# A change to a kernel

A Trainium2 kernel in raw Bass for eight cores. Each change is traced through the code before it is run; then its result is given, and at the end why.

## The inputs

From the reference program:

~~~python
kernel_name = 'mk_seq_preln_d1_jaxref_1024_a62dc0'
~~~

The reference program's inputs, by name, type and shape, before any split over the cores:

~~~text
L0_attn_x: float32 [8, 2048, 1024]
L0_attn_W_charge: float32 [1, 1024]
L0_attn_b_charge: float32 [1]
L0_attn_W_shell: float32 [64, 1024]
L0_attn_b_shell: float32 [64]
L0_attn_omega: float32 [32, 64]
L0_attn_rff_bias: float32 [32]
L0_attn_W_combine: float32 [64, 320]
L0_attn_W_v: float32 [1024, 1024]
L0_attn_b_v: float32 [1024]
L0_attn_W_out: float32 [1024, 1024]
L0_attn_b_out: float32 [1024]
L0_attn_log_temp: float32 []
L0_ffn_gate_w: float32 [16, 1024]
L0_ffn_expert_bias: float32 [16]
L0_ffn_w1: float32 [16, 512, 1024]
L0_ffn_b1: float32 [16, 512]
L0_ffn_w2: float32 [16, 1024, 512]
L0_ffn_b2: float32 [16, 1024]
L0_ffn_w3: float32 [16, 512, 1024]
L0_ffn_b3: float32 [16, 512]
L0_ffn_sw1: float32 [1024, 1024]
L0_ffn_sb1: float32 [1024]
L0_ffn_sw2: float32 [1024, 1024]
L0_ffn_sb2: float32 [1024]
L0_ffn_sw3: float32 [1024, 1024]
L0_ffn_sb3: float32 [1024]
~~~

## The kernel

This version passes the check below. Parts that the changes do not touch are left out, as marked.

~~~python
import math
import numpy as np
import ml_dtypes
import concourse.bass as bass
import concourse.mybir as mybir
from concourse.bass_utils import run_bass_kernel_spmd
F32 = mybir.dt.float32
BF16 = mybir.dt.bfloat16
AF = mybir.ActivationFunctionType
ALU = mybir.AluOpType
AX = mybir.AxisListType
I32 = mybir.dt.int32
N = 2048
D = 1024
NTT = 16
NDC = 8
DFF = 512
NE = 16
FDFF = 1024
RFF_SCALE = math.sqrt(2.0 / 64.0) * math.sqrt(math.exp(-0.5))
MAGS = [math.sqrt(abs((-1.0) ** m / math.factorial(m)) + 1e-10) for m in range(5)]
TWO_PI = 2.0 * math.pi
C1 = 6.28125
C2 = TWO_PI - C1
PI_LO = float(np.nextafter(np.float32(np.pi), np.float32(0.0)))
DECAY = 0.03
BIGC = 12582912.0
CONSTVALS = [1e-5, 1.0, math.pi / 2, -0.5, -1.0, 0.5, 0.0, 0.1, BIGC, -BIGC, 0.0, 0.0]
SMALL = [("sq", 1024), ("gate", 128), ("om", 128), ("wc", 192), ("bv", 8)]
BIASES = [("sq", 1), ("rff", 1), ("lt", 1), ("ebias", 16), ("b1", 64), ("b3", 64), ("sb1", 8), ("sb3", 8)]
NSMALL, NBIAS = sum(n for _, n in SMALL), sum(n for _, n in BIASES)
def column_of(table):
    at, out = 0, {}
    for nm, n in table:
        out[nm] = slice(at, at + n)
        at += n
    return out
SMALL_AT, BIAS_AT = column_of(SMALL), column_of(BIASES)
WEIGHT_SHAPES = {
# ... lines 40 to 45 left out
SB = 320
TB = 256
NOV = (2 * N - 1) // TB
NBLK = NE + NOV
NTILE = 3 * NE + 2 * NOV
NSLOT = NTILE * 128
OVER = NE * 384
PRECAST = (1, 3, 5, 7)
UNUSED = 4.0 * N
ROUTE_ROW = [
# ... lines 56 to 65 left out
    def __init__(self, sem, known):
        self.sem = sem
        self.known = known
        self.at = {}
        self.n = 0
    def tick(self, *name):
        self.n += 1
        self.at[name] = self.n
        return self.sem, 1
    def of(self, *name):
        return self.sem, self.known.get(name, 1)
    def last(self):
        return self.sem, max(self.n, 1)
def program(known):
    nc = bass.Bass("TRN2", target_bir_lowering=False)
    x_in = nc.dram_tensor("x_in", [N, D], F32, kind="ExternalInput").ap()
    out = nc.dram_tensor("out", [N, D], F32, kind="ExternalOutput").ap()
    W = {k: nc.dram_tensor(k, shp, F32, kind="ExternalInput").ap() for k, shp in WEIGHT_SHAPES.items()}
    w13_bf = nc.dram_tensor("w13_bf", [max(1, len(PRECAST)), 128, 8192], BF16, kind="Internal").ap()
    w2_bf = nc.dram_tensor("w2_bf", [max(1, len(PRECAST)), 128, 4096], BF16, kind="Internal").ap()
    hs_dr = nc.dram_tensor("hs_dr", [2, 128, 8192], BF16, kind="Internal").ap()
    sw13_bf = nc.dram_tensor("sw13_bf", [2, 128, 8192], BF16, kind="Internal").ap()
    ln2_dr = nc.dram_tensor("ln2_dr", [N, D], BF16, kind="Internal").ap()
    y_dr = nc.dram_tensor("y_dr", [2 * N, D], F32, kind="Internal").ap()
# ... lines 90 to 92 left out
    cv = np.tile(np.array(CONSTVALS, np.float32)[None, :], (128, 1))
# ... lines 94 to 99 left out
    route_np = np.concatenate([np.tile(row[None, :], (128, 1)), p_], axis=1)
# ... lines 101 to 103 left out
    A = nc.alloc_sbuf_tensor
# ... lines 105 to 108 left out
    hbuf = A("hbuf", [128, 8192], BF16)
    scr8 = A("scr8", [128, 2048], F32)
    pPT = A("pPT", [128, 2048], BF16)
    stage = [A("stage0", [128, 1024], BF16), A("stage1", [128, 1024], BF16)]
# ... lines 113 to 115 left out
    idf = A("idf", [128, 128], F32)
# ... lines 117 to 133 left out
    gatew = scr8[:, 512:768]
# ... lines 135 to 148 left out
    NR = sum(len(v) for _, v in ROUTE_ROW)
# ... lines 150 to 158 left out
    sidx = keepi[:, k0 + 110:k0 + 110 + NTILE]
    flag_f = rtmp[:, 0:NTILE]
    widx = keepi[:, k0 + 188:k0 + 188 + NOV]
    bo1 = keepf[:, k0 + 204:k0 + 264]
    bo3 = keepf[:, k0 + 264:k0 + 324]
    onehot = keepf[0:16, k0 + 324:k0 + 324 + NOV]
    token_f = keepf[:, k0 + 340:k0 + 340 + NTILE]
    at_place = [warena[:, 16384 + i * 1024: 17408 + i * 1024] for i in range(2)]
    at_tile = [warena[:, 18432:19680], pPT[:, 0:1248]]
    b1nat = s1a[0:16, 0:512]
    b3nat = s1c[0:16, 0:512]
    b2bf = pPT[0:16, 1024:2048]
    xg = [(stage[0][:, :], stage[1][:, :], pPT[:, 0:1024]), (pPT[:, 1024:2048], hbuf[:, 3840:4864])]
    xT = [hbuf[:, 0:2560], fmB[:, 12288:14336]]
    hT = [hbuf[:, 2560:3840], fmB[:, 14336:15360]]
    bsil = [s1a[:, 0:SB], s1c[:, 0:SB], hbuf[:, 4864:5504].bitcast(F32), hbuf[:, 5504:6144].bitcast(F32)]
    W13 = [warena[:, 8192:16384], fmA[:, 0:8192]]
    W2 = [warena[:, 16384:20480], fmA[:, 8192:12288]]
    W13o, W2o = fmB[:, 0:8192], fmB[:, 8192:12288]
    SW2 = warena[:, 8192:16384]
    SHARED_AT = (8192, 0)
    ybuf = [warena[:, i * 2048:(i + 1) * 2048].bitcast(F32) for i in range(4)]
    yall = fmA[:, :].bitcast(F32)
    ssil = [hbuf[:, 4096:5120].bitcast(F32), hbuf[:, 5120:6144].bitcast(F32)]
    gatewT = scr8[:, 1024:2048].bitcast(BF16)
# ... lines 184 to 186 left out
    P = nc.alloc_psum_tensor
    psA = P("psA", [128, 512], F32)
    psB = P("psB", [128, 512], F32)
    psG = P("psG", [128, 512], F32)
    psH = P("psH", [128, 512], F32)
    psC = P("psC", [128, 512], F32)
    psD = P("psD", [128, 512], F32)
    psE_f = P("psE", [128, 512], F32)
    psE, psG_b = psE_f[:, :].bitcast(BF16), psG[:, :].bitcast(BF16)
    psF = P("psF", [128, 512], F32)
    pe = Done(nc.alloc_semaphore("pe_done"), known.get("pe", {}))
    act = Done(nc.alloc_semaphore("act_done"), known.get("act", {}))
    dve = Done(nc.alloc_semaphore("dve_done"), known.get("dve", {}))
    pool = Done(nc.alloc_semaphore("pool_done"), known.get("pool", {}))
    sem = {}
    def landed(name):
        if name not in sem:
            sem[name] = nc.alloc_semaphore("landed_" + name)
        return sem[name]
    def lnT(dc, c0, c1):
        return fmA[:, dc * N + c0: dc * N + c1]
    def hbanks(k):
        return (psA, psB) if k == 0 else (psD, psH)
    def block_tokens(b):
        return SB if b % 2 == 0 else TB
    def block_rows(b):
        return (128, 128, 64) if b % 2 == 0 else (128, 128)
    def block_tile(b, i):
        return 3 * (b // 2) + i if b % 2 == 0 else 3 * NE + 2 * (b // 2) + i
    def hidden_bank(b, fc, w):
        return (psA, psB, psG)[(8 * b + 2 * fc + w) % 3]
    out_turn = {}
# ... lines 219 to 221 left out
    out_key = list(out_turn)
    def block_weights(b):
        x = b // 2
        return (W13[x % 2], W2[x % 2]) if b % 2 == 0 else (W13o, W2o)
    def weights_landed(kind, b):
        x = b // 2
        if b % 2:
            return landed(kind + "_over"), 16 * (x + 1)
        if x in PRECAST:
            return landed(f"{kind}_fetched"), 16 * (PRECAST.index(x) + 1)
        return landed(f"{kind}_cast{x % 2}"), 16 * (len([y for y in range(x % 2, x, 2) if y not in PRECAST]) + 1)
    def ybanks(ts):
        return (psC, psD) if ts % 2 == 0 else (psF, psH)
    wv_nat, wo_t = warena[:, 0:8192], warena[:, 8192:16384]
# ... lines 236 to 247 left out
    def tp(k, c):
        at = 4096 + c % 2 * 1536 + k * 512
        return hbuf[:, at:at + 512]
    def wvo(dc):
        return fmB[:, 12288 + dc * 1024: 13312 + dc * 1024] if dc < 4 else warena[:, 12288 + dc * 1024: 13312 + dc * 1024]
    def vpp(kt):
        return fmB[:, kt * 1024:(kt + 1) * 1024] if kt < 12 else warena[:, kt * 1024 - 8192: kt * 1024 - 7168]
    def probsT(c, kt):
        at = (14336, 0, 8192, 0 if kt < 8 else 12288)[c] + kt * 512
        return warena[:, at:at + 512]
# ... lines 258 to 260 left out
    def ln_stage(ln, tt):
        return stage[tt % 2][:, :] if ln == 1 else ln2_ring[tt % 7]
    def ln1_bank(tt):
        return psE if tt % 2 == 0 else psG_b
# ... lines 265 to 269 left out
    def pair(*key):
        return (psC, psD) if pair_turn[key] % 2 == 0 else (psF, psH)
    def pair_freed(*key):
        kind, i = pair_key[pair_turn[key] - 2]
        return act.of("wvev1", i) if kind == "w" else dve.of("beff1") if kind == "b" else \
            act.of("vev1", i) if kind == "v" else dve.of("x1b", i)
    def rows_beside(tt):
        c, r = divmod(tt, 4)
        tiles = (r, 4 + r) if c == 0 else (8 + r,) if c == 1 else (12 + r,) if c == 2 else ()
        return [(qi, b) for qi in tiles for b in range(qi // 4 + 1)]
    def keys_beside(tt):
        c, r = divmod(tt, 4)
        return [(c - 1, c * r + i) for i in range(c)]
# ... lines 283 to 297 left out
    def score_bank(*key):
        return (psA, psB)[score_turn[key] % 2]
    def score_freed(*key):
        n = score_turn[key] - 2
        if n < 0:
            return dve.of("t2", 4 + n)
        kind, a, b = score_key[n]
        return dve.of("rmx", a, b) if kind == "r" else act.of("exp", a, b) if kind == "t" else act.of("mxe", a)
    def den_bank(qi):
        return psG if qi < 4 or qi % 2 == 0 else psB
    def den_freed(qi):
        return dve.of("gev", gates_after(qi - 3)[-1]) if qi >= 4 and gates_after(qi - 3) else             dve.of("rden", qi - 1 if qi <= 4 else qi - 2)
    def gates_after(qi):
        return [tt - 1 for tt in turned_after(qi) if tt >= 1]
    def turned_after(qi):
        return [qi - 3] if 3 <= qi < 8 else [5, 6] if qi == 8 else [qi - 2] if qi > 8 else []
    def gpsimd_program(e):
        e.wait_ge(*dve.of("ones"))
        e.affine_select(idbf[:, :], ones1[:, :], [[1, 128]], ALU.is_equal, 0.0,
                        channel_multiplier=-1).then_inc(*pool.tick("idbf"))
        e.dma_start(out=bout_row, in_=W["L0_attn_b_out"][None, :]).then_inc(landed("bo"), 16)
        for g in range(8):
# ... lines 320 to 324 left out
        def pieces(ap):
            return ap.rearrange("p (a b) -> p a b", b=2048)
        def expert_hidden(x):
            return W["w13"][x * 128:(x + 1) * 128, :]
        def expert_output(x):
            return W["w2"][x * 128:(x + 1) * 128, :]
        def cast_hidden(x):
            e.dma_start(out=pieces(W13[x % 2]), in_=pieces(expert_hidden(x))).then_inc(landed(f"w13_cast{x % 2}"), 16)
        def cast_output(x):
            e.dma_start(out=pieces(W2[x % 2]), in_=pieces(expert_output(x))).then_inc(landed(f"w2_cast{x % 2}"), 16)
        def cast_shared(half):
            at = SHARED_AT[half]
            e.dma_start(out=pieces(warena[:, at:at + 8192]), in_=pieces(W["sw13"][half])
                        ).then_inc(landed(f"sw13_{half}"), 16)
        for i, x in enumerate(PRECAST):
            e.dma_start(out=pieces(w13_bf[i]), in_=pieces(expert_hidden(x))).then_inc(landed(f"cw13_{x}"), 16)
# ... lines 341 to 346 left out
        assert NE * 128 == N
        def gather_x(b):
            for i, n in enumerate(block_rows(b)):
                c = block_tile(b, i)
                e.indirect_dma_start(out=xg[b % 2][i][0:n, :], out_offset=None, in_=ln2_dr,
                                     in_offset=bass.IndirectOffsetOnAxis(ap=gidx[0:n, c:c + 1], axis=0),
                                     bounds_check=lim_x, oob_is_err=False).then_inc(landed(f"xg{b % 2}"), 16)
        def gather_hidden(j):
            e.indirect_dma_start(out=W13o, out_offset=None, in_=W["w13"],
                                 in_offset=bass.IndirectOffsetOnAxis(ap=widx[:, j:j + 1], axis=0),
                                 bounds_check=lim_x, oob_is_err=False).then_inc(landed("w13_over"), 16)
        def gather_output(j):
            e.indirect_dma_start(out=W2o, out_offset=None, in_=W["w2"],
                                 in_offset=bass.IndirectOffsetOnAxis(ap=widx[:, j:j + 1], axis=0),
                                 bounds_check=lim_x, oob_is_err=False).then_inc(landed("w2_over"), 16)
        def scatter_y(b, i):
            n, c, r = block_rows(b)[i], block_tile(b, i), out_turn[b, i] % 4
            e.wait_ge(*dve.of("yev", b, i))
            e.indirect_dma_start(out=y_dr,
                                 out_offset=bass.IndirectOffsetOnAxis(ap=sidx[0:n, c:c + 1], axis=0),
                                 in_=ybuf[r][0:n, :], in_offset=None,
                                 bounds_check=lim_y, oob_is_err=False).then_inc(landed(f"ysc{r}"), 16)
        e.wait_ge(*pe.of("sh3", 0, 3, 3))
        cast_hidden(0)
        e.wait_ge(*pe.of("places", 3))
        cast_output(0)
        for i in range(7):
            e.wait_ge(landed(f"ln2s{i}"), LN2_STORES[i])
        e.wait_ge(*dve.of("gidx"))
        gather_x(0)
        e.wait_ge(*dve.of("shm", 31))
        e.memset(xg[1][1], 0.0).then_inc(*pool.tick("xz1", 1))
        e.wait_ge(*pool.last())
        gather_x(1)
        if 1 not in PRECAST:
            cast_hidden(1)
            cast_output(1)
        e.wait_ge(landed("hs0"), 16)
        gather_hidden(0)
        e.wait_ge(landed("hs1"), 16 * 4)
        gather_output(0)
        e.wait_ge(*pe.of("btr2", 0))
        gather_x(2)
        for b in range(NBLK + 1):
            x = b // 2
            if b >= 1:
                scatter_y(b - 1, 0)
            if b % 2 == 0 and b + 3 < NBLK:
                e.wait_ge(*pe.of("btr", b + 1))
                gather_x(b + 3)
            if b >= 1:
                scatter_y(b - 1, 1)
            if b % 2 and b + 3 < NBLK:
                e.wait_ge(*pe.of("btr2", b + 1))
                gather_x(b + 3)
            if b % 2 and x + 1 < NOV:
                e.wait_ge(*pe.of("bh", b))
                gather_hidden(x + 1)
            if b % 2 == 0 and x + 2 < NE and x + 2 not in PRECAST:
                e.wait_ge(*pe.of("bh", b))
                cast_hidden(x + 2)
            if b == NBLK - 3:
                e.wait_ge(*pe.of("bh", b))
                e.dma_start(out=pieces(SW2), in_=pieces(W["sw2"])).then_inc(landed("sw2"), 16)
            if b % 2 and b >= 1:
                scatter_y(b - 1, 2)
            x = (b - 1) // 2
            if b >= 1 and (b - 1) % 2 and x + 1 < NOV:
                e.wait_ge(*pe.of("by", b - 1, 1))
                gather_output(x + 1)
            if b % 2 and x + 2 < NE and x + 2 not in PRECAST:
                e.wait_ge(*pe.of("by", b - 1, 2))
                cast_output(x + 2)
            if b == NBLK - 2:
                e.wait_ge(*pe.of("btr2", NBLK - 1))
                e.memset(gate_rows, 1.0).then_inc(*pool.tick("gate1"))
                e.memset(bias_rows, 0.0).then_inc(*pool.tick("bias0"))
                e.wait_ge(*pool.last())
                e.dma_start(out=b2bf, in_=W["L0_ffn_b2"]).then_inc(landed("b2"), 16)
                e.dma_start(out=bias_rows[32:33, :], in_=W["L0_ffn_sb2"][None, :]).then_inc(landed("sb2"), 16)
    def hidden_part(ap, tc):
        return ap.rearrange("p (f t) -> p f t", t=2048)[:, :, tc * 512:(tc + 1) * 512]
    def sync_program(e):
# ... lines 430 to 446 left out
        def fetch_hidden(i, x):
            e.wait_ge(landed(f"cw13_{x}"), 16)
            if x >= 2:
                e.wait_ge(*pe.of("bh", 2 * (x - 2)))
            e.dma_start(out=W13[x % 2], in_=w13_bf[i]).then_inc(landed("w13_fetched"), 16)
        def fetch_output(i, x):
            e.wait_ge(landed(f"cw2_{x}"), 16)
            if x >= 2:
                e.wait_ge(*pe.of("by", 2 * (x - 2), 2))
            e.dma_start(out=W2[x % 2], in_=w2_bf[i]).then_inc(landed("w2_fetched"), 16)
        e.wait_ge(*dve.of("widx"))
        e.dma_start(out=b1nat, in_=W["L0_ffn_b1"]).then_inc(landed("b1nat"), 16)
        e.dma_start(out=b3nat, in_=W["L0_ffn_b3"]).then_inc(landed("b3nat"), 16)
        e.wait_ge(*dve.of("shm", 15))
        e.dma_start(out=hs_dr[0], in_=fmB[:, 0:8192]).then_inc(landed("hs0"), 16)
        for tc in range(4):
            e.wait_ge(*dve.of("shm", 19 + 4 * tc))
            e.dma_start(out=hidden_part(hs_dr[1], tc), in_=hidden_part(fmB[:, 8192:16384], tc)
                        ).then_inc(landed("hs1"), 16)
        for i, x in enumerate(PRECAST):
            fetch_hidden(i, x)
            fetch_output(i, x)
        e.wait_ge(*pe.of("by", NBLK - 2, 1))
        for half in range(2):
            e.dma_start(out=fmB[:, half * 8192:(half + 1) * 8192], in_=hs_dr[half]).then_inc(landed(f"hsr{half}"), 16)
        for r in range(4):
            e.wait_ge(landed(f"ysc{r}"), 16 * len(range(r, len(out_turn), 4)))
        for ts in range(NTT):
            r = ts % 4
            if ts >= 4:
                e.wait_ge(*dve.of("yadd2", ts - 4))
            e.dma_start(out=yall[:, r * 2048: r * 2048 + 1024], in_=y_dr[ts * 128:(ts + 1) * 128, :]
                        ).then_inc(landed(f"yt{r}"), 16)
            e.dma_start(out=yall[:, r * 2048 + 1024: r * 2048 + 2048], in_=y_dr[N + ts * 128: N + (ts + 1) * 128, :]
                        ).then_inc(landed(f"yt{r}"), 16)
        for r in range(4):
            e.wait_ge(landed(f"out{r}"), 16 * NTT // 4)
    def tensor_program(e):
        def group(ps, pairs, first=True, final=True):
            n = len(pairs)
            for i, (l, r) in enumerate(pairs):
                m = e.matmul(ps, l, r, start=first and i == 0, stop=final and i == n - 1)
            return m
        def group2(pc, pd, lhs, rc, rd_, pre_c=(), pre_d=(), first=True, final=True):
            for i, (l, r) in enumerate(pre_c):
                e.matmul(pc, l, r, start=i == 0, stop=False)
            for i, (l, r) in enumerate(pre_d):
                e.matmul(pd, l, r, start=i == 0, stop=False)
            n = len(lhs)
            for i, l in enumerate(lhs):
                opens = first and i == 0 and not pre_c
                closes = final and i == n - 1
                e.matmul(pc, l, rc[i], start=opens, stop=closes)
                m = e.matmul(pd, l, rd_[i], start=opens, stop=closes)
            return m
        def transposes(outs, ins, iden):
            for o, i in zip(outs, ins):
                b, p = i.base_partition(), i.shape[0]
                m = e.transpose(o, i, iden[b:b + p, b:b + p])
            return m
        def ln_transpose(ln, tt):
            e.wait_ge(*dve.of("lnm", ln, tt))
            bank = ln1_bank(tt) if ln == 1 else psE
            transposes([bank[:, dc * 128:(dc + 1) * 128] for dc in range(8)],
                       [ln_stage(ln, tt)[:, dc * 128:(dc + 1) * 128] for dc in range(8)],
                       idbf).then_inc(*pe.tick("lntr", ln, tt))
        e.wait_ge(*pool.of("idbf"))
        for s in range(20):
            if s < NTT:
# ... lines 516 to 527 left out
            if s % 4 == 3 and 7 <= s:
                c = (s - 7) // 4
                e.wait_ge(*act.of("sqr", c))
                if c >= 1:
                    e.wait_ge(*dve.of("n2m", c - 1))
                group(psF[0:64, :], [(ones_f[0:64, :], kbuf[c % 2][0:64, :])]).then_inc(*pe.tick("n2", c))
        def proj(c):
            e.wait_ge(*dve.of("shn", c))
            if c < 2:
                e.wait_ge(*act.of("evac", 2 + c))
            else:
                e.wait_ge(*dve.of("t2", c - 2))
            group((psA, psB)[c % 2][:, :], [(w_om, shn[c])]).then_inc(*pe.tick("proj", c))
        def phi(c):
            e.wait_ge(*dve.of("tp1", c))
            if c < 2:
                e.wait_ge(*act.of("lnev", 1, 14 + c))
            else:
                e.wait_ge(*dve.of("phik", c - 2))
            group((psE_f, psG)[c % 2][0:64, :], [(w_c[0], tp(0, c)), (w_c[1], tp(1, c)), (w_c[2], tp(2, c)[0:64, :])]
                  ).then_inc(*pe.tick("phi", c))
        def fold(dc):
            pc, pd = pair("w", dc)
            if dc == 0:
                e.wait_ge(landed("wv"), 16)
                e.wait_ge(landed("woT"), 16)
            if dc == 1:
                e.wait_ge(*dve.of("n2m", 3))
            if dc >= 2:
                e.wait_ge(*pair_freed("w", dc))
            group2(pc[:, :], pd[:, :], [wv_nat[:, m * 1024 + dc * 128: m * 1024 + (dc + 1) * 128] for m in range(8)],
                   [wo_t[:, m * 1024: m * 1024 + 512] for m in range(8)],
                   [wo_t[:, m * 1024 + 512:(m + 1) * 1024] for m in range(8)]).then_inc(*pe.tick("wvo", dc))
# ... lines 561 to 584 left out
        def row_scores(qi, b):
            c, r = divmod(qi, 4)
            ps = score_bank("r", qi, b)
            w = 512 if b < c else (r + 1) * 128
            e.wait_ge(*score_freed("r", qi, b))
            e.wait_ge(*dve.of("phik", c))
            m = e.matmul(ps[:, 0:w], phiQ[0:64, qi * 128:(qi + 1) * 128], phiK[0:64, b * 512: b * 512 + w],
                         start=True, stop=b < c)
            if b == c:
                m = e.matmul(ps[:, r * 128:(r + 1) * 128], idbf[:, :], cmask[:, :], start=False, stop=True)
            m.then_inc(*pe.tick("rs", qi, b))
        def max_rows(c):
            e.wait_ge(*score_freed("m", c, 0))
            e.wait_ge(*dve.of("mx3", c))
            transposes([score_bank("m", c, 0)[:, :].bitcast(BF16)[64:67, r * 128:(r + 1) * 128] for r in range(4)],
                       [mx3[:, r * 3:(r + 1) * 3] for r in range(4)], idbf).then_inc(*pe.tick("mxt", c))
        def key_scores(c, kt):
            ps = score_bank("t", c, kt)
            r0 = max(0, kt - 4 * c) * 128
            e.wait_ge(*score_freed("t", c, kt))
            e.wait_ge(*act.of("mxe", c))
            m = e.matmul(ps[:, r0:512], phiK[0:67, kt * 128:(kt + 1) * 128], phiQ[0:67, c * 512 + r0:(c + 1) * 512],
                         start=True, stop=kt < 4 * c)
            if kt >= 4 * c:
                m = e.matmul(ps[:, r0:r0 + 128], cmask[:, :], idbf[:, :], start=False, stop=True)
            m.then_inc(*pe.tick("ks", c, kt))
# ... lines 611 to 630 left out
        def gate(tt, bank):
            e.wait_ge(*act.of("lnev", 2, tt))
            at = 32 + tt % 2 * 16
            group(bank[:, at:at + 16], [(lnT(dc, tt * 128, (tt + 1) * 128), wgate[:, dc * 16:(dc + 1) * 16])
                                       for dc in range(NDC)]).then_inc(*pe.tick("g", tt))
        def turn_ln2(tt):
            if tt >= 1:
                e.wait_ge(*act.of("lnev", 2, tt - 1))
            else:
                e.wait_ge(*dve.of("phik", 2))
            ln_transpose(2, tt)
# ... lines 642 to 675 left out
        def block_transpose(b, i):
            n = block_rows(b)[i]
            if i == 0:
                e.wait_ge(landed(f"xg{b % 2}"), 16 * len(block_rows(b)) * (b // 2 + 1))
            if i > 0:
                e.wait_ge(*act.of("xtev", b, i - 1))
            elif b > 0:
                e.wait_ge(*act.of("xtev", b - 1, len(block_rows(b - 1)) - 1))
            transposes([psE[:, dc * n:(dc + 1) * n] for dc in range(8)],
                       [xg[b % 2][i][0:n, dc * 128:(dc + 1) * 128] for dc in range(8)],
                       idbf).then_inc(*pe.tick(("btr0", "btr", "btr2")[i], b))
        for half in range(2):
            HB = SHARED_AT[half]
            e.wait_ge(landed(f"sw13_{half}"), 16)
            for tc in range(4):
                if half == 0 and tc == 3:
                    e.wait_ge(*act.of("lnev", 2, NTT - 1))
                for fc in range(4):
# ... lines 694 to 702 left out
                    group(p1[:, :], [(warena[:, HB + dc * 512 + fc * 128: HB + dc * 512 + (fc + 1) * 128],
                                      lnT(dc, tc * 512, (tc + 1) * 512)) for dc in range(NDC)]
                          ).then_inc(*pe.tick("sh1", half, tc, fc))
                    if j >= 2:
                        e.wait_ge(*dve.of("shm", j - 2))
                    group(p3[:, :], [(warena[:, HB + 4096 + dc * 512 + fc * 128: HB + 4096 + dc * 512 + (fc + 1) * 128],
                                      lnT(dc, tc * 512, (tc + 1) * 512)) for dc in range(NDC)]
                          ).then_inc(*pe.tick("sh3", half, tc, fc))
                    if 27 <= j < 30:
                        block_transpose(0, j - 27)
# ... lines 713 to 731 left out
                    if j == 15:
# ... lines 733 to 741 left out
                        m.then_inc(*pe.tick("bsel"))
        def block_hidden(b, half):
            w13, nb = block_weights(b)[0], block_tokens(b)
            if half == 0:
                e.wait_ge(*weights_landed("w13", b))
                e.wait_ge(*act.of("xtev", b, len(block_rows(b)) - 1))
            for fc in (2 * half, 2 * half + 1):
                for w in range(2):
                    g = 8 * b + 2 * fc + w
                    if g >= 3:
                        e.wait_ge(*(act.of("bsi", (g - 3) // 2) if g % 2 else dve.of("hm", (g - 3) // 2)))
                    m = group(hidden_bank(b, fc, w)[:, 0:nb],
                              [(w13[:, w * 4096 + dc * 512 + fc * 128: w * 4096 + dc * 512 + (fc + 1) * 128],
                                xT[b % 2][:, dc * nb:(dc + 1) * nb]) for dc in range(NDC)])
                    m.then_inc(*(pe.tick("bh", b) if (fc, w) == (3, 1) else pe.tick("bg", b, fc, w)))
        def block_out(b, i):
            w2, nb, n, u = block_weights(b)[1], block_tokens(b), block_rows(b)[i], out_turn[b, i]
            if i == 0:
                e.wait_ge(*weights_landed("w2", b))
                e.wait_ge(*dve.of("hm", 4 * b + 3))
            pc, pd = ybanks(u)
            if u >= 2:
                e.wait_ge(*dve.of("yev", *out_key[u - 2]))
            group2(pc[0:n, :], pd[0:n, :],
                   [hT[b % 2][:, fc * nb + i * 128: fc * nb + i * 128 + n] for fc in range(4)],
                   [w2[:, fc * 1024: fc * 1024 + 512] for fc in range(4)],
                   [w2[:, fc * 1024 + 512:(fc + 1) * 1024] for fc in range(4)]
                   ).then_inc(*pe.tick("by", b, i))
        e.wait_ge(*dve.of("shm", 31))
        e.wait_ge(*dve.of("bo3"))
        for b in range(NBLK + 1):
            for half in range(2):
                if b < NBLK:
                    block_hidden(b, half)
                if b + 1 < NBLK:
                    block_transpose(b + 1, half)
                if b >= 1:
                    block_out(b - 1, half)
            if b % 2:
                if b + 1 < NBLK:
                    block_transpose(b + 1, 2)
                block_out(b - 1, 2)
        for b4 in range(4):
            if b4:
                e.wait_ge(*dve.of("gtev", b4 - 1))
            else:
                e.wait_ge(*dve.of("yev", NBLK - 1, 2))
            transposes([psF[0:16, i * 128:(i + 1) * 128] for i in range(4)],
                       [gatew[:, (b4 * 4 + i) * 16:(b4 * 4 + i + 1) * 16] for i in range(4)],
                       idf).then_inc(*pe.tick("gtr", b4))
        e.wait_ge(landed("sw2"), 16)
        e.wait_ge(landed("hsr0"), 16)
        e.wait_ge(landed("hsr1"), 16)
        e.wait_ge(landed("b2"), 16)
        e.wait_ge(landed("sb2"), 16)
        e.wait_ge(*dve.of("gtev", 3))
        for ts in range(NTT):
            pc, pd = ybanks(ts)
            if ts >= 2:
                e.wait_ge(*dve.of("sye1", ts - 2))
            gT = gate_rows[:, ts * 128:(ts + 1) * 128]
            group2(pc[:, :], pd[:, :],
                   [fmB[:, fcg * 2048 + ts * 128: fcg * 2048 + (ts + 1) * 128] for fcg in range(8)],
                   [SW2[:, fcg * 1024: fcg * 1024 + 512] for fcg in range(8)],
                   [SW2[:, fcg * 1024 + 512:(fcg + 1) * 1024] for fcg in range(8)],
                   pre_c=[(gT, bias_rows[:, 0:512])], pre_d=[(gT, bias_rows[:, 512:1024])]
                   ).then_inc(*pe.tick("sy", ts))
    def scalar_program(e):
        for g in range(0, 8, 2):
            e.dma_start(out=xres[:, g * 2048:(g + 1) * 2048].rearrange("p (t d) -> p t d", d=D),
                        in_=x_in[g * 256:(g + 1) * 256, :].rearrange("(t p) d -> p t d", p=128)
                        ).then_inc(landed(f"x{g}"), 16)
# ... lines 814 to 822 left out
        def ln_rstd(ln, tt):
            ag = aggo[:, tt % 2 * 2: tt % 2 * 2 + 2]
            lc = lncol[:, tt % 2 * 2: tt % 2 * 2 + 2]
            e.wait_ge(*dve.of("bag", ln, tt))
            e.activation(lc[:, 0:1], ag[:, 1:2], AF.Ln, bias=1e-5).then_inc(*act.tick("lnv", ln, tt))
            e.wait_ge(*act.last())
            e.activation(lc[:, 1:2], lc[:, 0:1], AF.Exp, scale=-0.5).then_inc(*act.tick("rstd", ln, tt))
        def ln_evict(ln, tt):
            bank = ln1_bank(tt) if ln == 1 else psE
            e.wait_ge(*pe.of("lntr", ln, tt))
            if ln == 2:
                e.dma_start(out=ln2_dr[tt * 128 + 64:(tt + 1) * 128, :], in_=ln_stage(2, tt)[64:128, :]
                            ).then_inc(landed(f"ln2s{tt % 7}"), 16)
            if ln == 2 and tt % 4 == 0:
                e.wait_ge(*pe.of("vp", tt + 3))
            e.copy(fmA_3d[:, :, tt * 128:(tt + 1) * 128],
                   bank.rearrange("p (c t) -> p c t", t=128)).then_inc(*act.tick("lnev", ln, tt))
# ... lines 840 to 861 left out
        def fold_evict(dc):
            pc, pd = pair("w", dc)
            e.wait_ge(*pe.of("wvo", dc))
            e.copy(wvo(dc)[:, 0:512], pc[:, :]).then_inc(*act.tick("wvev0", dc))
            e.copy(wvo(dc)[:, 512:1024], pd[:, :]).then_inc(*act.tick("wvev1", dc))
        def turns(c):
            e.wait_ge(*dve.of("prb", c))
            e.activation(kbuf[c % 2], (psA, psB)[c % 2][:, :], AF.Copy, bias=BIGC, scale=1.0 / TWO_PI
                         ).then_inc(*act.tick("k", c))
            e.wait_ge(*act.last())
            e.activation(kbuf[c % 2], kbuf[c % 2], AF.Copy, bias=-BIGC).then_inc(*act.tick("kr", c))
        def sines(c):
            e.wait_ge(*dve.of("tcl", c))
            if c >= 2:
                e.wait_ge(*pe.of("phi", c - 2))
            e.activation(tp(0, c), tbuf[c % 2], AF.Sin).then_inc(*act.tick("sin", c))
            e.activation(kbuf[c % 2][64:128, :], scr8[64:128, c * 512:(c + 1) * 512], AF.Square
                         ).then_inc(*act.tick("q2", c))
            e.wait_ge(*act.last())
            e.activation(tbuf[c % 2][64:128, :], kbuf[c % 2][64:128, :], AF.Square).then_inc(*act.tick("q4", c))
        e.activation(scr8[64:128, :], scr8[64:128, :], AF.Tanh).then_inc(*act.tick("tanh"))
        turns(0)
        turns(1)
# ... lines 885 to 897 left out
        def exp_keys(c, kt):
            r0 = max(0, kt - 4 * c) * 128
            e.wait_ge(*pe.of("ks", c, kt))
            if c == 2 and kt == 0:
                e.wait_ge(*pe.of("wvo", 7))
            if c == 3 and kt == 0:
                e.wait_ge(*pe.of("pv", 7))
            e.activation(probsT(c, kt)[:, r0:512], score_bank("t", c, kt)[:, r0:512], AF.Exp, scale=cols[:, 3:4]
                         ).then_inc(*act.tick("exp", c, kt))
        def max_evict(c):
            e.wait_ge(*pe.of("mxt", c))
            e.copy(phiQ[64:67, c * 512:(c + 1) * 512], score_bank("m", c, 0)[:, :].bitcast(BF16)[64:67, 0:512]
                   ).then_inc(*act.tick("mxe", c))
        def beside_values(tt):
            if tt >= 4 and tt % 4 == 0:
                max_evict(tt // 4 - 1)
            for c, kt in keys_beside(tt):
                exp_keys(c, kt)
            pc, pd = pair("v", tt)
            e.wait_ge(*pe.of("vp", tt))
            if tt == 4:
                e.wait_ge(*dve.of("phik", 3))
            e.copy(vpp(tt)[:, 0:512], pc[:, :]).then_inc(*act.tick("vev0", tt))
            e.copy(vpp(tt)[:, 512:1024], pd[:, :]).then_inc(*act.tick("vev1", tt))
        for tt in range(12):
            beside_values(tt)
# ... lines 924 to 936 left out
        def xt_evict(b, i):
            n, nb = block_rows(b)[i], block_tokens(b)
            e.wait_ge(*pe.of(("btr0", "btr", "btr2")[i], b))
            if b >= 2 and i == 0:
                e.wait_ge(*pe.of("bh", b - 2))
            if b == 1 and i == 0:
                e.wait_ge(landed("hs1"), 16 * 4)
            e.copy(xT[b % 2].rearrange("p (c t) -> p c t", t=nb)[:, :, i * 128: i * 128 + n],
                   psE[:, 0:8 * n].rearrange("p (c t) -> p c t", t=n)).then_inc(*act.tick("xtev", b, i))
        for j in range(32):
            half, tc, fc = j // 16, j // 4 % 4, j % 4
            e.wait_ge(*pe.of("sh1", half, tc, fc))
            if j >= 2:
                e.wait_ge(*dve.of("shm", j - 2))
            if j == 3:
                e.wait_ge(*dve.of("gev", NTT - 1))
                e.activation(s1c[:, 0:256], s1a[:, 0:256], AF.Sigmoid).then_inc(*act.tick("gsig"))
            e.activation(ssil[j % 2], hbanks(j % 2)[0][:, :], AF.Silu,
                         bias=bsb1[:, half * 4 + fc: half * 4 + fc + 1]).then_inc(*act.tick("ssi", j))
            if j < 2:
                ln_evict(2, NTT - 2 + j)
# ... lines 958 to 960 left out
        for b in range(NBLK):
            nb, x = block_tokens(b), b // 2
            for fc in range(4):
                n = 4 * b + fc
                bias = bb1[:, fc * 16 + x: fc * 16 + x + 1] if b % 2 == 0 else bo1[:, fc * NOV + x: fc * NOV + x + 1]
                e.wait_ge(*pe.of("bg", b, fc, 0))
                if n >= 4:
                    e.wait_ge(*dve.of("hm", n - 4))
                e.activation(bsil[n % 4][:, 0:nb], hidden_bank(b, fc, 0)[:, 0:nb], AF.Silu, bias=bias
                             ).then_inc(*act.tick("bsi", n))
                if fc % 2 and b + 1 < NBLK:
                    xt_evict(b + 1, fc // 2)
            if b % 2 and b + 1 < NBLK:
                xt_evict(b + 1, 2)
        for g in range(NTT):
            e.wait_ge(*dve.of("yadd2", g))
            e.dma_start(out=out[g * 128:(g + 1) * 128, :], in_=xres[:, g * D:(g + 1) * D]
                        ).then_inc(landed(f"out{g % 4}"), 16)
    def vector_program(e):
        def after_own():
            e.wait_ge(*dve.last())
        e.memset(ones1[:, :], 1.0).then_inc(*dve.tick("ones"))
        e.memset(ones_f[:, :], 1.0).then_inc(*dve.tick("onesf"))
        e.memset(phiK[64:67, :], 1.0).then_inc(*dve.tick("onesk"))
        e.wait_ge(landed("small"), 16)
        e.tensor_copy(wsq, wstage[:, 0:1024]).then_inc(*dve.tick("ev_sq"))
        e.tensor_copy(wsm[:, :], wstage[:, 1024:NSMALL]).then_inc(*dve.tick("ev_small"))
# ... lines 988 to 998 left out
        e.reciprocal(cols[:, 3:4], cols[:, 5:6]).then_inc(*dve.tick("invt"))
        e.wait_ge(*pool.of("idbf"))
        e.tensor_copy(idf[:, :], idbf[:, :]).then_inc(*dve.tick("idf"))
        def ln_stats(ln, tt):
            par = tt % 2
            bn = bno[:, par * 12:(par + 1) * 12]
            xt = xres[:, tt * D:(tt + 1) * D]
            e.bn_stats(bn[:, 0:6], xt[:, 0:512]).then_inc(*dve.tick("bna", ln, tt))
            e.bn_stats(bn[:, 6:12], xt[:, 512:1024]).then_inc(*dve.tick("bnb", ln, tt))
            after_own()
            e.bn_aggr(aggo[:, par * 2:(par + 1) * 2], bn).then_inc(*dve.tick("bag", ln, tt))
        def ln_scale(ln, tt):
            par = tt % 2
            e.wait_ge(*act.of("rstd", ln, tt))
            if ln == 1 and tt >= 2:
                e.wait_ge(*pe.of("lntr", 1, tt - 2))
            elif ln == 2 and tt >= 7:
                e.wait_ge(*pe.of("lntr", 2, tt - 7))
                e.wait_ge(landed(f"ln2s{tt % 7}"), 32 * (tt // 7))
            elif ln == 2:
                e.wait_ge(*pe.of("lntr", 1, NTT - 1))
            e.tensor_scalar(ln_stage(ln, tt), xres[:, tt * D:(tt + 1) * D], aggo[:, par * 2: par * 2 + 1],
                            lncol[:, par * 2 + 1: par * 2 + 2], ALU.subtract, ALU.mult).then_inc(*dve.tick("lnm", ln, tt))
        for s in range(23):
# ... lines 1023 to 1028 left out
            if s % 4 == 0 and 8 <= s:
                c = (s - 8) // 4
                e.wait_ge(*pe.of("n2", c))
                e.tensor_scalar_max(tbuf[c % 2][0:64, :], psF[0:64, :], 1e-24).then_inc(*dve.tick("n2m", c))
            if s % 4 == 2 and 10 <= s:
                c = (s - 10) // 4
# ... lines 1035 to 1037 left out
        def phases(c):
            ps = (psA, psB)[c % 2][:, :]
            e.wait_ge(*pe.of("proj", c))
            e.tensor_scalar(ps, ps, rff, 64.0 * TWO_PI, ALU.add, ALU.add).then_inc(*dve.tick("prb", c))
        def reduced(c):
            ps = (psA, psB)[c % 2][:, :]
            e.wait_ge(*act.of("kr", c))
            e.scalar_tensor_tensor(tbuf[c % 2], kbuf[c % 2], -C1, ps, ALU.mult, ALU.add).then_inc(*dve.tick("t1", c))
            after_own()
            e.scalar_tensor_tensor(tbuf[c % 2], kbuf[c % 2], -C2, tbuf[c % 2], ALU.mult, ALU.add
                                   ).then_inc(*dve.tick("t2", c))
            after_own()
            e.tensor_scalar(tbuf[c % 2], tbuf[c % 2], PI_LO, -PI_LO, ALU.min, ALU.max).then_inc(*dve.tick("tcl", c))
# ... lines 1051 to 1063 left out
        def features(c):
            ps = (psE_f, psG)[c % 2][0:64, :]
            e.wait_ge(*pe.of("phi", c))
            if c == 0:
                e.wait_ge(landed("qexp"), 16)
                e.wait_ge(landed("kexp"), 16)
            e.tensor_tensor(phiQ[0:64, c * 512:(c + 1) * 512], ps, qexp_t[:, c * 512:(c + 1) * 512], ALU.mult
                            ).then_inc(*dve.tick("phiq", c))
            e.tensor_tensor(phiK[0:64, c * 512:(c + 1) * 512], ps, kexp_t[:, c * 512:(c + 1) * 512], ALU.mult
                            ).then_inc(*dve.tick("phik", c))
# ... lines 1074 to 1109 left out
        def row_maxima(tt):
            for qi, b in rows_beside(tt):
                w = 512 if b < qi // 4 else (qi % 4 + 1) * 128
                e.wait_ge(*pe.of("rs", qi, b))
                e.reduce_max(mxp[:, qi * 4 + b: qi * 4 + b + 1], score_bank("r", qi, b)[:, 0:w], AX.X
                             ).then_inc(*dve.tick("rmx", qi, b))
# ... lines 1116 to 1130 left out
        def gate(tt, bank):
            at = 32 + tt % 2 * 16
            e.wait_ge(*pe.of("g", tt))
            e.tensor_copy(s1a[:, tt * 16:(tt + 1) * 16], bank[:, at:at + 16]).then_inc(*dve.tick("gev", tt))
# ... lines 1135 to 1147 left out
        def v3(ap):
            return ap.rearrange("p (a b) -> p a b", b=16)
        def turned(ap):
            return ap.rearrange("p (b a) -> p a b", a=16)
        def per_token(ap):
            return ap.unsqueeze(2).broadcast_to([128, 16, 16])
        def per_expert(ap):
            return ap.unsqueeze(1).broadcast_to([128, 16, 16])
# ... lines 1156 to 1158 left out
        def pick(mask):
            after_own()
            e.reduce_max(best, v3(biased), AX.X).then_inc(*dve.tick("best"))
            after_own()
            e.tensor_tensor(v3(rtmp), v3(biased), per_token(best), ALU.is_equal).then_inc(*dve.tick("ties"))
            after_own()
            e.tensor_tensor(v3(rtmp), v3(rtmp), per_expert(rc["rev"]), ALU.mult).then_inc(*dve.tick("ranked"))
            after_own()
            e.reduce_max(cand, v3(rtmp), AX.X).then_inc(*dve.tick("first"))
            after_own()
            e.tensor_tensor(v3(mask), v3(rtmp), per_token(cand), ALU.is_equal).then_inc(*dve.tick("mask"))
        def routing():
# ... lines 1171 to 1205 left out
            e.wait_ge(*pe.of("rank"))
            e.tensor_copy(rtot, psF[:, 256:512]).then_inc(*dve.tick("rtot"))
            after_own()
            e.tensor_tensor_scan(rinc, rc["keep"], rtot, 0.0, ALU.mult, ALU.add).then_inc(*dve.tick("rinc"))
            after_own()
            e.tensor_tensor(rtot, rinc, rtot, ALU.subtract).then_inc(*dve.tick("rexc"))
            after_own()
            e.tensor_tensor(rpos, psF[:, 0:256], rtot, ALU.add).then_inc(*dve.tick("rpos"))
            yield
            count = rinc.rearrange("p (b a) -> p b a", a=16)[:, :, 15:16]
# ... lines 1216 to 1267 left out
            e.tensor_tensor(cmp3, rsum.unsqueeze(1).broadcast_to([128, NOV, 16]),
                            rc["jj"].unsqueeze(2).broadcast_to([128, NOV, 16]), ALU.is_le).then_inc(*dve.tick("exc"))
            after_own()
            e.reduce_sum(excol[:, 0:NOV], cmp3, AX.X).then_inc(*dve.tick("ex"))
            after_own()
            e.tensor_scalar(onehot, excol[0:16, 0:NOV], rc["p"][0:16, :], None, ALU.is_equal
                            ).then_inc(*dve.tick("onehot"))
            e.tensor_scalar(widx, excol[:, 0:NOV], 128.0, rc["p"], ALU.mult, ALU.add).then_inc(*dve.tick("widx"))
        after_own()
        route = routing()
        for j in range(32):
            half, tc, fc = j // 16, j // 4 % 4, j % 4
            fcg = half * 4 + fc
            e.wait_ge(*pe.of("sh3", half, tc, fc))
            e.wait_ge(*act.of("ssi", j))
            e.scalar_tensor_tensor(fmB[:, fcg * 2048 + tc * 512: fcg * 2048 + (tc + 1) * 512],
                                   hbanks(j % 2)[1][:, :], bsb3[:, fcg: fcg + 1], ssil[j % 2], ALU.add, ALU.mult
                                   ).then_inc(*dve.tick("shm", j))
            if j < 3:
                gate(NTT - 3 + j, psG)
            if j >= 2:
                next(route, None)
            if j == 13:
                e.wait_ge(*pe.of("places", 3))
                e.tensor_copy(flag_f, psF[:, NTILE:2 * NTILE]).then_inc(*dve.tick("slp"))
                after_own()
                e.scalar_tensor_tensor(token_f, psF[:, 0:NTILE], 128.0, flag_f, ALU.mult, ALU.add
# ... lines 1295 to 1305 left out
            if j == 16:
                e.wait_ge(*pe.of("bsel"))
                e.tensor_copy(bo1, psC[:, 0:4 * NOV]).then_inc(*dve.tick("bo1"))
                e.tensor_copy(bo3, psC[:, 64:64 + 4 * NOV]).then_inc(*dve.tick("bo3"))
        after_own()
        def evict_y(b, i):
            n, u = block_rows(b)[i], out_turn[b, i]
            pc, pd = ybanks(u)
            e.wait_ge(*pe.of("by", b, i))
            if u >= 4:
                e.wait_ge(landed(f"ysc{u % 4}"), 16 * (u // 4))
            e.tensor_copy(ybuf[u % 4][0:n, 0:512], pc[0:n, :]).then_inc(*dve.tick("yev0", b, i))
            e.tensor_copy(ybuf[u % 4][0:n, 512:1024], pd[0:n, :]).then_inc(*dve.tick("yev", b, i))
        for b in range(NBLK + 1):
            nb, x = block_tokens(b), b // 2
            for fc in range(4):
                n = 4 * b + fc
                if b < NBLK:
                    bias = bb3[:, fc * 16 + x: fc * 16 + x + 1] if b % 2 == 0 else bo3[:, fc * NOV + x: fc * NOV + x + 1]
                    e.wait_ge(*act.of("bsi", n))
                    e.wait_ge(*(pe.of("bh", b) if fc == 3 else pe.of("bg", b, fc, 1)))
                    if fc == 0 and b >= 2:
                        e.wait_ge(*pe.of("by", b - 2, len(block_rows(b - 2)) - 1))
                    e.scalar_tensor_tensor(hT[b % 2][:, fc * nb:(fc + 1) * nb], hidden_bank(b, fc, 1)[:, 0:nb], bias,
                                           bsil[n % 4][:, 0:nb], ALU.add, ALU.mult).then_inc(*dve.tick("hm", n))
                if fc % 2 and b >= 1:
                    evict_y(b - 1, fc // 2)
            if b % 2:
                evict_y(b - 1, 2)
        e.wait_ge(*pool.of("gate1"))
        for b4 in range(4):
            e.wait_ge(*pe.of("gtr", b4))
            e.tensor_copy(gatewT[0:16, b4 * 512:(b4 + 1) * 512], psF[0:16, 0:512]).then_inc(*dve.tick("gtev", b4))
        for ts in range(NTT):
            pc, pd = ybanks(ts)
            r = ts % 4
            xs = xres[:, ts * D:(ts + 1) * D]
            e.wait_ge(*pe.of("sy", ts))
            e.tensor_tensor(xs[:, 0:512], pc[:, :], xs[:, 0:512], ALU.add).then_inc(*dve.tick("sye0", ts))
            e.tensor_tensor(xs[:, 512:1024], pd[:, :], xs[:, 512:1024], ALU.add).then_inc(*dve.tick("sye1", ts))
            e.wait_ge(landed(f"yt{r}"), 32 * (ts // 4 + 1))
            after_own()
            e.scalar_tensor_tensor(xs, yall[:, r * 2048: r * 2048 + 1024], gval[:, ts: ts + 1], xs, ALU.mult, ALU.add
                                   ).then_inc(*dve.tick("yadd1", ts))
            after_own()
            e.scalar_tensor_tensor(xs, yall[:, r * 2048 + 1024: r * 2048 + 2048], gval[:, 16 + ts: 17 + ts], xs,
                                   ALU.mult, ALU.add).then_inc(*dve.tick("yadd2", ts))
    with nc.Block() as block:
        block.tensor(tensor_program)
# ... lines 1355 to 1359 left out
def build_nc():
    _, counted = program({})
    nc, again = program(counted)
    assert again == counted
    return nc
_NC_CACHE = {}
def laid_out(inputs):
    g = {k: np.asarray(v, dtype=np.float32) for k, v in inputs.items() if k != "L0_attn_x"}
    def on_partitions(w):
        return w.T.reshape(-1, 128, w.shape[0]).transpose(1, 0, 2).reshape(128, -1)
# ... lines 1370 to 1380 left out
    small[0:64, SMALL_AT["om"]] = np.tile(g["L0_attn_omega"].T, (1, 4))
# ... lines 1382 to 1385 left out
    biases[:, BIAS_AT["rff"]] = np.tile(g["L0_attn_rff_bias"], 4)[:, None]
# ... lines 1387 to 1394 left out
def kernel(**inputs):
    x = np.ascontiguousarray(np.asarray(inputs["L0_attn_x"], dtype=np.float32))
    if "nc" not in _NC_CACHE:
        _NC_CACHE["nc"] = build_nc()
    nc = _NC_CACHE["nc"]
    warr = laid_out(inputs)
    in_maps = [dict(x_in=x[c], **warr) for c in range(8)]
    res = run_bass_kernel_spmd(nc, in_maps, core_ids=list(range(8)))
    return np.stack([np.asarray(r["out"]) for r in res.results], axis=0)
~~~

## The check

Each version is built for the chip and then run in the instruction-level simulator with its race detector on. The run must end, and the outputs must be finite and agree with the reference within bounds. A version can fail by a data race, a semaphore race, a deadlock, NaN or inf, wrong values, a read of memory that it has not written, or a refusal by the build. The simulator fills memory that was never written with NaN and refuses most reads of bytes that still belong to an earlier tile.

## Change 1, to the kernel above

~~~diff
--- before.py
+++ after.py
@@ -168,7 +168,7 @@
     b1nat = s1a[0:16, 0:512]
     b3nat = s1c[0:16, 0:512]
     b2bf = pPT[0:16, 1024:2048]
-    xg = [(stage[0][:, :], stage[1][:, :], pPT[:, 0:1024]), (pPT[:, 1024:2048], hbuf[:, 3840:4864])]
+    xg = [(stage[0][:, :], stage[1][:, :], pPT[:, 0:1024]), (pPT[:, 1024:2048], scr8[:, 1024:1536].bitcast(BF16))]
     xT = [hbuf[:, 0:2560], fmB[:, 12288:14336]]
     hT = [hbuf[:, 2560:3840], fmB[:, 14336:15360]]
     bsil = [s1a[:, 0:SB], s1c[:, 0:SB], hbuf[:, 4864:5504].bitcast(F32), hbuf[:, 5504:6144].bitcast(F32)]
@@ -203,6 +203,7 @@
         if name not in sem:
             sem[name] = nc.alloc_semaphore("landed_" + name)
         return sem[name]
+    GATE_BANKS = (psA, psB, psG, psE_f)
     def lnT(dc, c0, c1):
         return fmA[:, dc * N + c0: dc * N + c1]
     def hbanks(k):
@@ -373,12 +374,12 @@
         for i in range(7):
             e.wait_ge(landed(f"ln2s{i}"), LN2_STORES[i])
         e.wait_ge(*dve.of("gidx"))
-        gather_x(0)
-        e.wait_ge(*dve.of("shm", 31))
         e.memset(xg[1][1], 0.0).then_inc(*pool.tick("xz1", 1))
         e.wait_ge(*pool.last())
+        gather_x(0)
         gather_x(1)
         if 1 not in PRECAST:
+            e.wait_ge(*dve.of("shm", 31))
             cast_hidden(1)
             cast_output(1)
         e.wait_ge(landed("hs0"), 16)
@@ -402,6 +403,9 @@
             if b % 2 and x + 1 < NOV:
                 e.wait_ge(*pe.of("bh", b))
                 gather_hidden(x + 1)
+            if b >= 1 and (b - 1) % 2 and (b - 1) // 2 + 1 < NOV:
+                e.wait_ge(*pe.of("by", b - 1, 1))
+                gather_output((b - 1) // 2 + 1)
             if b % 2 == 0 and x + 2 < NE and x + 2 not in PRECAST:
                 e.wait_ge(*pe.of("bh", b))
                 cast_hidden(x + 2)
@@ -411,9 +415,6 @@
             if b % 2 and b >= 1:
                 scatter_y(b - 1, 2)
             x = (b - 1) // 2
-            if b >= 1 and (b - 1) % 2 and x + 1 < NOV:
-                e.wait_ge(*pe.of("by", b - 1, 1))
-                gather_output(x + 1)
             if b % 2 and x + 2 < NE and x + 2 not in PRECAST:
                 e.wait_ge(*pe.of("by", b - 1, 2))
                 cast_output(x + 2)
@@ -466,8 +467,8 @@
         for i, x in enumerate(PRECAST):
             fetch_hidden(i, x)
             fetch_output(i, x)
-        e.wait_ge(*pe.of("by", NBLK - 2, 1))
         for half in range(2):
+            e.wait_ge(*(pe.of("by", NBLK - 2, 1) if half else pe.of("bh", NBLK - 2)))
             e.dma_start(out=fmB[:, half * 8192:(half + 1) * 8192], in_=hs_dr[half]).then_inc(landed(f"hsr{half}"), 16)
         for r in range(4):
             e.wait_ge(landed(f"ysc{r}"), 16 * len(range(r, len(out_turn), 4)))
@@ -775,30 +776,27 @@
                     block_hidden(b, half)
                 if b + 1 < NBLK:
                     block_transpose(b + 1, half)
+                if b == NBLK and half == 0:
+                    e.wait_ge(*dve.of("hm", 4 * NBLK - 1))
+                    for b4 in range(4):
+                        transposes([GATE_BANKS[b4][0:16, i * 128:(i + 1) * 128] for i in range(4)],
+                                   [gatew[:, (b4 * 4 + i) * 16:(b4 * 4 + i + 1) * 16] for i in range(4)],
+                                   idf).then_inc(*pe.tick("gtr", b4))
                 if b >= 1:
                     block_out(b - 1, half)
             if b % 2:
                 if b + 1 < NBLK:
                     block_transpose(b + 1, 2)
                 block_out(b - 1, 2)
-        for b4 in range(4):
-            if b4:
-                e.wait_ge(*dve.of("gtev", b4 - 1))
-            else:
-                e.wait_ge(*dve.of("yev", NBLK - 1, 2))
-            transposes([psF[0:16, i * 128:(i + 1) * 128] for i in range(4)],
-                       [gatew[:, (b4 * 4 + i) * 16:(b4 * 4 + i + 1) * 16] for i in range(4)],
-                       idf).then_inc(*pe.tick("gtr", b4))
         e.wait_ge(landed("sw2"), 16)
         e.wait_ge(landed("hsr0"), 16)
         e.wait_ge(landed("hsr1"), 16)
         e.wait_ge(landed("b2"), 16)
         e.wait_ge(landed("sb2"), 16)
-        e.wait_ge(*dve.of("gtev", 3))
+        e.wait_ge(*act.of("gtev", 3))
         for ts in range(NTT):
             pc, pd = ybanks(ts)
-            if ts >= 2:
-                e.wait_ge(*dve.of("sye1", ts - 2))
+            e.wait_ge(*(dve.of("sye1", ts - 2) if ts >= 2 else dve.of("yev", *out_key[ts - 2])))
             gT = gate_rows[:, ts * 128:(ts + 1) * 128]
             group2(pc[:, :], pd[:, :],
                    [fmB[:, fcg * 2048 + ts * 128: fcg * 2048 + (ts + 1) * 128] for fcg in range(8)],
@@ -972,6 +970,10 @@
                     xt_evict(b + 1, fc // 2)
             if b % 2 and b + 1 < NBLK:
                 xt_evict(b + 1, 2)
+        e.wait_ge(*pool.of("gate1"))
+        for b4 in range(4):
+            e.wait_ge(*pe.of("gtr", b4))
+            e.copy(gatewT[0:16, b4 * 512:(b4 + 1) * 512], GATE_BANKS[b4][0:16, :]).then_inc(*act.tick("gtev", b4))
         for g in range(NTT):
             e.wait_ge(*dve.of("yadd2", g))
             e.dma_start(out=out[g * 128:(g + 1) * 128, :], in_=xres[:, g * D:(g + 1) * D]
@@ -1332,10 +1334,6 @@
                     evict_y(b - 1, fc // 2)
             if b % 2:
                 evict_y(b - 1, 2)
-        e.wait_ge(*pool.of("gate1"))
-        for b4 in range(4):
-            e.wait_ge(*pe.of("gtr", b4))
-            e.tensor_copy(gatewT[0:16, b4 * 512:(b4 + 1) * 512], psF[0:16, 0:512]).then_inc(*dve.tick("gtev", b4))
         for ts in range(NTT):
             pc, pd = ybanks(ts)
             r = ts % 4
~~~

### Trace

1. The hunks in order:
- `xg[1][1]` moves from `hbuf[:, 3840:4864]` to `scr8[:, 1024:1536].bitcast(BF16)`.
- `GATE_BANKS = (psA, psB, psG, psE_f)` is added.
- GpSimd prologue: the `xz1` memset and `gather_x(1)` lose the `shm 31` wait, which moves under `if 1 not in PRECAST`.
- GpSimd loop: `gather_output` moves ahead of `cast_hidden`, the `sw2` load and `scatter_y(b - 1, 2)`.
- Sync: the `hsr0` load waits on `bh` of NBLK-2 instead of `by(NBLK-2, 1)`.
- Tensor: gate transposes move into the b == NBLK trip, into four banks; the `sy` loop gets new waits.
- Scalar: four copies into `gatewT`, ticking `act gtev`. Vector: the old copies and the `gate1` wait go.

2. Constants. NOV = 4095 // 256 = 15, NBLK = 31, so blocks run 0..30. Even blocks have 3 row tiles and odd ones 2. Output turns number 16*3 + 15*2 = 78, u = 0..77.

3. New `xg[1][1]`: 512 fp32 columns become 1024 bf16, the width that the gather rows and the 8 transposes of 128 need. The operand is SBUF, legal for GpSimd, DMA and TensorE. `gatew` is `scr8[:, 512:768]`, disjoint. `gatewT` is `scr8[:, 1024:2048]`, so the new buffer overlaps it. Does the gate memset or copy hit a live gather? The last odd block is 29, gathered at Pool b = 26. Its tile 1 is read by the transposes ticking `btr` 29. `e.memset(gate_rows, 1.0)` follows `pe.of("btr2", NBLK - 1)`, that is `btr2` 30, issued by TensorE a trip later. The Trainium skill (the TensorE page) states that matmuls complete in program order, and a transpose is a matmul. The overlap closes on that wait.

4. Does anything else live in `scr8[:, 1024:1536]` from the memset to block 29? The memset follows `dve.of("gidx")`. Values needed after `gate1` (`sidx`, `bo3`, `gval`, `gatew`) already had to avoid the columns of `gatewT`, as far as `gate_rows` covers them. Routing temporaries such as `rtmp` are defined in left-out lines, as is the exact place of `gate_rows`, and routing is partly left out. If a temporary sat in those columns and were touched by VectorE after `gidx`, the early memset would race. No printed line shows that; it remains a risk.

5. The dropped `shm 31` wait. PRECAST contains 1, so the moved wait is never emitted. The old region 3840:4864 overlapped `ssil[0]` at `hbuf[:, 4096:5120]`, which `shm` reads through j = 31; the new region does not. `gather_x(1)` also writes `pPT[:, 1024:2048]`, overlapping `at_tile[1]` = `pPT[:, 0:1248]`. The visible route at j = 13 waits `pe.of("places", 3)` before `slp` and `token_f`, from which the indices follow, and Pool itself waited `places 3` before `cast_output(0)`. Readers through `places` are finished. The shared-expert and `bsel` operands printed (`warena`, `fmA`, `b1nat`, `b3nat`) are not in `pPT`.

6. Do later Pool instructions need the lost wait? `gather_hidden(0)` writes `fmB[:, 0:8192]`: it waits `hs0`, whose DMA followed `shm 15`, the last half-0 write; the `widx` wait precedes that DMA on the sync queue. `gather_output(0)` writes 8192:12288 after `hs1` reaches 64; the fourth store followed `shm 31`. All four increments must land for 64, so no partial count passes. Closed.

7. Initial values in `xg[1][1]`: rows whose index is out of bounds are skipped by the gather. The memset precedes `e.wait_ge(*pool.last())`, then both gathers, so the rows are zero first, and TensorE waits the `xg1` count. The move of `gather_x(0)` behind the memset changes no count.

8. `gather_output` moved. The condition holds at b = 2, 4, ..., 28, giving j = (b-1)//2 + 1 = 1..14; b = 30 gives 15, excluded. These are the same trips as before, and `x` still equals b//2 for `cast_hidden`. Could the earlier wait deadlock? At b = 2 Pool has just run `scatter_y(1, 1)`, which waits `yev(1, 1)`; VectorE produces that after `by(1, 1)`. The wait is therefore already met, at b = 28 likewise with `by(27, 1)`. `by(b-1, 1)` is the last reader of `W2o` for the odd block. Closed.

9. `hsr0`. It overwrites `fmB[:, 0:8192]`, which is `W13o`. The last odd block is 29, and `bh` 29 is ticked by (fc, w) = (3, 1), the last hidden group. `W2o`, `xT[1]` and `hT[1]` start at 8192, 12288 and 14336, all in half 1, which still waits `by(29, 1)`. The last gather into `W13o` is j = 14 at Pool b = 27, waited by TensorE before block 29. Closed.

10. Gate transposes at b = 31, half 0. `block_hidden` and `block_transpose` are skipped. TensorE waits `hm` 4*31-1 = 123, the last `hm`. Are all four banks free? psA, psB and psG hold hidden banks: `hm 123` waits `bsi 123`, and the ScalarE page's queue is FIFO per the Trainium skill, so every `bsi` read preceded it. psE is read last by `xt_evict(30, 2)`, at ScalarE b = 29, before the block-30 `bsi`. VectorE's concurrent `evict_y` reads psC/psD/psF/psH only. Outputs are [16, 128] x 4 = 512 fp32, one bank each; input, identity and output are fp32 as before, and nothing accumulates. `psE_f` is assigned before `GATE_BANKS`.

11. ScalarE copies: it waits `gate1`, then `gtr` b4, and reads 16 partitions of PSUM into bf16 SBUF, legal for ScalarE. While it reads psA, TensorE writes psB or later banks, and afterwards `ybanks`; no bank is shared. `gate1` comes from Pool b = 29 after `btr2` 30, which needs `xtev(30, 1)`, issued earlier on ScalarE; no cycle. VectorE no longer needs `gate1`, since it writes no `gatewT` now.

12. `sy` loop. ts = 0 uses psC/psD and waits `out_key[-2]`, u = 76, even, so the same pair. ts = 1 waits u = 77 for psF/psH. `out_turn` is built in left-out lines; the TensorE order ends (30, 0), (30, 1), (30, 2). Reading `gate_rows` follows `act.of("gtev", 3)`, which carries `gate1` with it; `bias_rows` follows `b2` and `sb2`, the latter issued after `pool.last()`. From ts = 2 on, `sye1` as before.

13. Does VectorE lose an order? After `evict_y(30, 2)` it waits `sy`, then `yt`, then `after_own()`; `yall` loads still follow all `ysc` counts. ScalarE's output DMAs wait `yadd2` and come after its copies, while `yadd2` needs only `sy`, which needs `gtev 3`, earlier on ScalarE. No cycle.

14. Forecast: the printed lines close every changed access. The riskiest is the early memset and gather in `scr8[:, 1024:1536]`; its end is closed by the `btr2` wait before the gate memset, and its start by the `gidx` wait, apart from the left-out temporaries. A race there would be the first fault; a pass is expected.

Verdict before the run: it passes the check (chance of passing: 76 in 100).

### Result

The version passed the check. It also gave the right result on a Trainium2 chip.

## Why change 1 passed

A near version failed with a data race:

~~~text
PsumBankConflict: PSUM bank conflict (core 0): PE WRITE(psC) and the earlier DVE READ(psC) both use PSUM bank 4, partitions 0-31, and nothing orders them: the earlier instruction is DVE instruction #701 and engine PE is only synchronized with DVE instructions through #700.
Prior Instruction I-9278 : DVE TensorCopy out=[dt.float32@warena_set:[[10240, 128], [1, 512]]] in=[dt.float32@psC_set:[[512, 128], [1, 512]]]  update:S[dve_done]++1
[cut]
~~~

From that version to this one:

~~~diff
--- before.py
+++ after.py
@@ -797,6 +797,5 @@
         for ts in range(NTT):
             pc, pd = ybanks(ts)
-            if ts >= 2:
-                e.wait_ge(*dve.of("sye1", ts - 2))
+            e.wait_ge(*(dve.of("sye1", ts - 2) if ts >= 2 else dve.of("yev", *out_key[ts - 2])))
             gT = gate_rows[:, ts * 128:(ts + 1) * 128]
             group2(pc[:, :], pd[:, :],
~~~

The place most easily broken is the start of the `sy` loop. In the kernel before, the gate transposes stood between the last blocks and `sy`, behind `e.wait_ge(*dve.of("yev", NBLK - 1, 2))`. That wait, and the `dve` `gtev` 3 wait after the transposes, also kept `sy` 0 and 1 off banks that VectorE was still evacuating. The change moves the transposes ahead of `block_out(30, 0)` and drops both waits; the `act` `gtev` wait that replaces the second says nothing about the evacuations that follow.

The near version kept `if ts >= 2`, so `sy` 0 had no VectorE wait. Its message names a PE write to psC and DVE #701, a `TensorCopy` from psC into `warena` at offset 0, which is `ybuf[0]`. Turn 76 is even (psC/psD) and 76 % 4 = 0, so this is likely `yev0` of that turn. TensorE knew VectorE only through #700: the wait of turn 77 is on turn 75.

The passing line is `dve.of("yev", *out_key[ts - 2])` for ts < 2. Index -2 is turn 76 (psC/psD) for ts = 0, and -1 is turn 77 (psF/psH) for ts = 1. The rule, from the PSUM page and the message alike, is that two engines on one bank and quadrant need an order. That `out_turn` counts tiles in TensorE's order is left out, but the message fits it.

The trace in hindsight. Three details are wrong, and no conclusion turns on them. Step 5 says that `shm` reads `ssil[0]` through j = 31, but `ssil[j % 2]` gives that buffer to the even j, so its last reader is `shm` 30. Step 10 credits the FIFO queue to the ScalarE page, while the PSUM and TensorE pages state it. Step 13 says that `yadd2` needs only `sy`, but it also needs the `yt` loads, as the same step says earlier; those loads wait for nothing later on ScalarE. Step 12 decided it: turns 76 and 77 are matched to the banks of `sy` 0 and 1 by parity, and the recount agrees (78 turns, `NBLK` 31, `hm` 123 last). Step 14 ranks the early `scr8` memset as riskiest, while the near version's run shows that the `sy` wait is the thin place; step 12 had closed it. Step 4 left open whether routing temporaries lie in `scr8[:, 1024:1536]`; the pass does not show where they lie, only that the simulator's detector reported no race there. Steps 5 and 12 lean on left-out lines, for the `bsel` operands and for the order of `out_turn`.

To carry over. When a block of work is moved to another engine or earlier in a queue, list every later access that its deleted waits also protected, and check that the first trips of the following loop, here `ts` 0 and 1, still wait for the last reader of each PSUM bank.
